# A change to a kernel

A Trainium2 kernel in Tile. Each change is traced through the code before it is run; then its result is given, and at the end why.

## The inputs

From the reference program:

~~~python
kernel_name = 'mk_conv_seq_d2_conv_nchw64_a5f704'
~~~

The reference program's inputs, by name, type and shape:

~~~text
x: float32 [8, 64, 64, 64]
L0_conv_wq: float32 [64, 64]
L0_conv_bq: float32 [64]
L0_conv_wk: float32 [64, 64]
L0_conv_bk: float32 [64]
L0_conv_wv: float32 [64, 64]
L0_conv_bv: float32 [64]
L1_conv_move1: float32 [1, 64, 1, 1]
L1_conv_w1: float32 [64, 64, 1, 1]
L1_conv_cb1: float32 [64]
L1_conv_gamma1: float32 [64]
L1_conv_beta1: float32 [64]
L1_conv_rm1: float32 [64]
L1_conv_rv1: float32 [64]
L1_conv_move3: float32 [1, 64, 1, 1]
L1_conv_w3: float32 [64, 64, 3, 3]
L1_conv_cb3: float32 [64]
L1_conv_gamma3: float32 [64]
L1_conv_beta3: float32 [64]
L1_conv_rm3: float32 [64]
L1_conv_rv3: float32 [64]
L1_conv_move5: float32 [1, 64, 1, 1]
L1_conv_w5: float32 [64, 64, 5, 5]
L1_conv_cb5: float32 [64]
L1_conv_gamma5: float32 [64]
L1_conv_beta5: float32 [64]
L1_conv_rm5: float32 [64]
L1_conv_rv5: float32 [64]
L1_conv_gw: float32 [64, 16]
L1_conv_gb: float32 [64]
~~~

## The kernel

This version passes the check below.

~~~python
from contextlib import ExitStack
import concourse.bass as bass
import concourse.tile as tile
from concourse import mybir
from concourse._compat import with_exitstack
from concourse.masks import make_identity
F32 = mybir.dt.float32
BF16 = mybir.dt.bfloat16
I32 = mybir.dt.int32
AF = mybir.ActivationFunctionType
ALU = mybir.AluOpType
AX = mybir.AxisListType
PSUM = bass.MemoryType.PSUM
P = 128
C = 64
HH = 64
N = HH * HH
KS = (1, 3, 5)
QB = 512
NQ = N // QB
NK = N // P
ROWS = QB // HH
H = C
BN_EPS = 1e-5
TAPS = [[(r, c) for r in range(k) for c in range(k)] for k in KS]
FIRST = [0, 1, 10, 35]
LOW, HIGH = 1e-20, 1e20
@with_exitstack
def conv_seq_kernel(ctx, tc, x, wq, wk, wv, vecs, w1, w3, w5, wtap, gw, out):
    nc = tc.nc
    n_pairs = x.shape[0] * x.shape[1] // P
    xf = x.rearrange("b c h w -> (b c) (h w)")
    of = out.rearrange("b c h w -> (b c) (h w)")
    img = [slice(0, C), slice(C, P)]
    cp = ctx.enter_context(tc.tile_pool(name="const", bufs=1))
    xp = ctx.enter_context(tc.tile_pool(name="xp", bufs=2))
    bp = ctx.enter_context(tc.tile_pool(name="blocks", bufs=10))
    ep = ctx.enter_context(tc.tile_pool(name="ep", bufs=4))
    fp = ctx.enter_context(tc.tile_pool(name="fp", bufs=1))
    sm = ctx.enter_context(tc.tile_pool(name="small", bufs=2))
    ps_s = ctx.enter_context(tc.tile_pool(name="ps_s", bufs=2, space=PSUM))
    ps_a = ctx.enter_context(tc.tile_pool(name="ps_a", bufs=1, space=PSUM))
    ps_m = ctx.enter_context(tc.tile_pool(name="ps_m", bufs=2, space=PSUM))
    def m_tile(name):
        return ps_m.tile([P, QB], F32, tag="m", name=name)
    def load_x(name, rows, queues=(nc.sync,)):
        xt = xp.tile([P, N], F32, tag="x", name=f"x_{name}")
        for c in range(4):
            cols = bass.ts(c, N // 4)
            queues[c % len(queues)].dma_start(out=xt[:, cols], in_=xf[rows, cols])
        return xt
    wq_s = cp.tile([P, P], F32, tag="wq", name="wq_s")
    wk_s = cp.tile([P, P], F32, tag="wk", name="wk_s")
    wv_s = cp.tile([P, P], F32, tag="wv", name="wv_s")
    gw_s = cp.tile([P, P], F32, tag="gw", name="gw_s")
    vec = cp.tile([P, 21], F32, tag="vec", name="vec")
    w_all = xp.tile([P, 35 * C], F32, tag="x", name="w_all")
    nc.scalar.dma_start(out=wq_s, in_=wq)
    nc.sync.dma_start(out=wk_s, in_=wk)
    xt = load_x("0", slice(0, P), (nc.sync, nc.scalar))
    nc.sync.dma_start(out=vec, in_=vecs)
    nc.scalar.dma_start(out=wv_s, in_=wv)
    w_tap = xp.tile([P, FIRST[3], C], F32, tag="v", name="w_tap")
    taps = [slice(0, C), slice(C, 10 * C), slice(10 * C, 35 * C)]
    for n in (2, 1, 0):
        for h in range(2):
            nc.sync.dma_start(
                out=w_all[img[h], taps[n]], in_=(w1, w3, w5)[n].rearrange("o i a b -> o (i a b)")
            )
    for h in range(2):
        nc.sync.dma_start(out=w_tap[img[h]], in_=wtap)
    nc.sync.dma_start(out=gw_s, in_=gw)
    move, cb, gamma = vec[:, 0:3], vec[:, 3:6], vec[:, 6:9]
    beta, rm, rv = vec[:, 9:12], vec[:, 12:15], vec[:, 15:18]
    bq_s, bv_s, gb_s = vec[:, 18:19], vec[:, 19:20], vec[:, 20:21]
    ones = cp.tile([P, P], F32, tag="ones", name="ones")
    nc.vector.memset(ones, 1.0)
    ident = cp.tile([P, P], F32, tag="ident", name="ident")
    make_identity(nc, ident)
    wu = cp.tile([P, P], F32, tag="wu", name="wu")
    nc.gpsimd.memset(wu, 0.0)
    fit = cp.tile([P, 2, n_pairs * (NQ + 1)], F32, tag="fit", name="fit")
    lim = cp.tile([P, 3], F32, tag="lim", name="lim")
    nc.vector.memset(lim[:, 0:1], -LOW)
    nc.vector.memset(lim[:, 1:2], HIGH)
    wt = cp.tile([P, FIRST[3], C], BF16, tag="wt", name="wt")
    pads = [k // 2 for k in KS]
    sy = [[]] + [
        [cp.tile([P, HH + k - 1, HH + k - 1], BF16, tag=f"s{k}{o}", name=f"s{k}{o}") for o in range(2)]
        for k in KS[1:]
    ]
    for t, pad in [(t, pad) for ts, pad in zip(sy, pads) for t in ts]:
        nc.gpsimd.memset(t[:, 0:pad, :], 0.0)
        nc.gpsimd.memset(t[:, HH + pad :, :], 0.0)
        nc.gpsimd.memset(t[:, pad : HH + pad, 0:pad], 0.0)
        nc.gpsimd.memset(t[:, pad : HH + pad, HH + pad :], 0.0)
    mm = cp.tile([P, P], F32, tag="mm", name="mm")
    kb = cp.tile([P, 1], F32, tag="kb", name="kb")
    bv2 = cp.tile([P, 1], F32, tag="bv2", name="bv2")
    ngb = cp.tile([P, 1], F32, tag="ngb", name="ngb")
    inv = cp.tile([P, 3], F32, tag="inv", name="inv")
    def warm(n):
        t = ps_s.tile([P, 2, QB], F32, tag="s", name="warm")[:, 0, :]
        for _ in range(n):
            nc.tensor.matmul(t[:, 0:P], ones, ones, start=True, stop=True)
    def projection():
        t = m_tile("mm_p")
        nc.tensor.matmul(t[:, 0:P], wq_s, wk_s, start=True, stop=True)
        nc.vector.tensor_copy(mm, t[:, 0:P])
    def key_bias():
        t = m_tile("kb_p")
        nc.tensor.matmul(t[:, 0:1], wk_s, bq_s, start=True, stop=True)
        nc.vector.tensor_copy(kb, t[:, 0:1])
    def vectors():
        nc.vector.tensor_scalar(inv, rv, BN_EPS, None, ALU.add)
        nc.vector.tensor_scalar(bv2, bv_s, 2.0, None, ALU.mult)
        nc.vector.tensor_scalar(ngb, gb_s, -1.0, None, ALU.mult)
        nc.scalar.activation(inv, inv, AF.Sqrt)
        nc.scalar.activation(lim[:, 2:3], ones[:, 0:1], AF.Exp)
    sf = cp.tile([P, 3], F32, tag="sf", name="sf")
    nm = cp.tile([P, 3], F32, tag="nm", name="nm")
    def weight_mean(n):
        one = slice(n, n + 1)
        nc.vector.tensor_reduce(nm[:, one], w_all[:, taps[n]], AX.X, ALU.add, negate=True)
        nc.vector.tensor_scalar(nm[:, one], nm[:, one], 1.0 / (C * KS[n] ** 2), None, ALU.mult)
    def weight_scale(n):
        one = slice(n, n + 1)
        nc.vector.tensor_reduce(
            sf[:, one], w_all[:, taps[n]], AX.X, ALU.add, apply_absolute_value=True
        )
        nc.vector.tensor_scalar(sf[:, one], sf[:, one], 1.0 / (C * KS[n] ** 2), None, ALU.mult)
    scale = cp.tile([P, 3], F32, tag="scale", name="scale")
    sh3 = cp.tile([P, 3], F32, tag="sh3", name="sh3")
    shift = cp.tile([P, 1], F32, tag="shift", name="shift")
    def norms():
        nc.vector.reciprocal(inv, inv)
        nc.vector.tensor_tensor(inv, inv, gamma, ALU.mult)
        nc.vector.tensor_tensor(scale, inv, sf, ALU.mult)
        nc.vector.tensor_tensor(sh3, cb, rm, ALU.subtract)
        nc.vector.tensor_tensor(sh3, sh3, inv, ALU.mult)
        nc.vector.tensor_tensor(sh3, sh3, beta, ALU.add)
        nc.vector.tensor_reduce(shift, sh3, AX.X, ALU.add)
    diag = cp.tile([C, 3, C], F32, tag="diag", name="diag")
    nmb = cp.tile([P, 3, C], F32, tag="nmb", name="nmb")
    def mean_rows():
        for n in range(3):
            nc.vector.tensor_scalar(diag[:, n, :], ident[0:C, 0:C], nm[0:C, n : n + 1], None, ALU.mult)
    def mean_rows_out():
        pm = m_tile("nmb_p")
        nc.tensor.matmul(
            pm[:, 0 : 3 * C], ones[0:C, :], diag.rearrange("p n c -> p (n c)"), start=True, stop=True
        )
        nc.vector.tensor_copy(nmb, pm[:, 0 : 3 * C].rearrange("p (n c) -> p n c", c=C))
    def centre(n):
        ws = w_tap[:, FIRST[n] : FIRST[n + 1], :]
        nc.vector.tensor_tensor(
            ws, ws, nmb[:, n : n + 1, :].broadcast_to([P, len(TAPS[n]), C]), ALU.add
        )
    def weight_signs(n):
        nc.scalar.activation(
            wt[:, FIRST[n] : FIRST[n + 1], :], w_tap[:, FIRST[n] : FIRST[n + 1], :], AF.Sign
        )
    class Pair:
        def __init__(self, name, xt):
            self.name, self.x = name, xt
            self.xs = sm.tile([P, 8], F32, tag="xs", name=f"xs_{name}")
            self.q, self.x2, self.s, self.y1, self.acc = {}, {}, {}, {}, {}
            self.es, self.r, self.joint = {}, {}, None
        def tile(self, pool, tag, i, shape=(P, QB), dtype=F32):
            return pool.tile(list(shape), dtype, tag=tag, name=f"{tag}_{self.name}_{i}")
        def mean_part(self, c, cols, scalar=False):
            if scalar:
                junk = ep.tile([P, N // 4], F32, tag="e", name=f"mean_{self.name}_{c}")
                nc.scalar.activation(
                    junk[:, 0 : cols.stop - cols.start],
                    self.x[:, cols],
                    AF.Identity,
                    accum_out=self.xs[:, c : c + 1],
                )
            else:
                nc.vector.tensor_reduce(self.xs[:, c : c + 1], self.x[:, cols], AX.X, ALU.add)
        def mean_scores(self, parts=4):
            xm = self.tile(sm, "xm", 0, (P, 1))
            nc.vector.tensor_reduce(xm, self.xs[:, 0:parts], AX.X, ALU.add)
            self.pm = m_tile(f"pm_{self.name}")
            nc.tensor.matmul(self.pm[:, 0:1], mm, xm, start=True, stop=True)
        def mean_scores_out(self):
            self.mx = self.tile(sm, "mx", 0, (P, 1))
            nc.vector.tensor_scalar(self.mx, self.pm[:, 0:1], 1.0 / N, None, ALU.mult)
            self.nmx = self.tile(sm, "nmx", 0, (P, 1))
            nc.vector.tensor_scalar(self.nmx, self.pm[:, 0:1], -1.0 / N, None, ALU.mult)
        def value_weights(self):
            self.v = self.tile(xp, "v", 0, (P, NK, P))
            wx = self.wx = self.tile(sm, "wx", 0, (P, C + 1))
            for b in range(2):
                nc.vector.tensor_copy(wx[img[b], 0:C], wv_s[img[b], img[b]])
            nc.vector.tensor_tensor(wx[:, C : C + 1], self.mx, kb, ALU.add)
        def values(self, g, unary=True):
            pv = ps_s.tile([P, 2, QB], F32, tag="s", name=f"pv_{self.name}_{g}")
            w = C + 1
            for i in range(4):
                for h in range(2):
                    for b in range(2):
                        nc.tensor.matmul(
                            pv[img[h], b, i * w : (i + 1) * w],
                            self.x[img[b], bass.ds((4 * g + i) * P + h * H, H)],
                            self.wx[img[b], :],
                            start=True,
                            stop=True,
                        )
            pvv = pv[:, :, 0 : 4 * w].rearrange("p b (t c) -> p b t c", c=w)
            nc.scalar.copy(
                self.v[:, 4 * g : 4 * g + 4, :].rearrange("p t (b c) -> p b t c", b=2),
                pvv[:, :, :, 0:C],
            )
            if unary:
                if g == 0:
                    self.eu = self.tile(sm, "eu", 0, (P, 2, NK))
                nc.scalar.activation(
                    self.eu[:, :, 4 * g : 4 * g + 4], pvv[:, :, :, C], AF.Exp
                )
        def unary_part(self, g):
            t = self.tile(sm, "cl", g)
            tv = t.rearrange("p (t b c) -> p b t c", b=2, c=C)
            nc.vector.tensor_tensor(
                tv,
                self.v[:, 4 * g : 4 * g + 4, :].rearrange("p t (b c) -> p b t c", b=2),
                self.eu[:, :, 4 * g : 4 * g + 4].unsqueeze(3).broadcast_to([P, 2, 4, C]),
                ALU.mult,
            )
            if g == 0:
                self.vu = t
            else:
                if g == 1:
                    old, self.vu = self.vu, self.tile(fp, "vu", 0)
                else:
                    old = self.vu
                nc.vector.tensor_tensor(self.vu, old, t, ALU.add)
        def unary_sum(self):
            su = self.tile(sm, "su2", 0, (P, 2))
            nc.vector.tensor_reduce(su, self.eu, AX.X, ALU.add)
            self.eub = self.tile(sm, "cl", "s")[:, 0:P]
            for b in range(2):
                nc.vector.tensor_scalar(self.eub[:, img[b]], ones[:, 0:C], su[:, b : b + 1], None, ALU.mult)
        def unary_end(self):
            po = self.po = m_tile(f"po_{self.name}")
            for t in range(4):
                nc.tensor.matmul(
                    po[:, 0:1], self.vu[:, bass.ts(t, P)], ones[:, 0:1], start=(t == 0), stop=(t == 3)
                )
            nc.tensor.matmul(po[:, 1:2], self.eub, ones[:, 0:1], start=True, stop=True)
        def unary_out(self):
            su = self.tile(sm, "su", 0, (P, 1))
            nc.vector.reciprocal(su, self.po[:, 1:2])
            self.check(su, n_pairs * NQ + int(self.name))
            self.ou = self.tile(sm, "ou", 0, (P, 1))
            nc.vector.scalar_tensor_tensor(self.ou, self.po[:, 0:1], su, bv2, ALU.mult, ALU.add)
        def shifted_unary(self):
            u = self.tile(sm, "u", 0, (P, 1))
            nc.vector.tensor_tensor(u, self.mx, kb, ALU.add)
            for b in range(2):
                nc.vector.tensor_scalar(wu[img[b], img[b]], ones[img[b], 0:C], u[img[b]], None, ALU.mult)
            us = self.tile(sm, "us", 0, (P, NQ))
            ux = self.tile(sm, "ux", 0, (P, NQ))
            um = self.tile(sm, "um", 0, (P, NQ))
            def logits(nb, again):
                pu = m_tile(f"pu_{self.name}_{nb}_{again}")
                nc.tensor.matmul(pu, wu, self.x[:, bass.ts(nb, QB)], start=True, stop=True)
                return pu
            for nb in range(NQ):
                nc.vector.tensor_reduce(um[:, nb : nb + 1], logits(nb, 0), AX.X, ALU.max)
            top = self.tile(sm, "top", 0, (P, 1))
            nc.vector.tensor_reduce(top, um, AX.X, ALU.max, negate=True)
            for nb in range(NQ):
                one = slice(nb, nb + 1)
                eu = self.tile(sm, "cl", f"e{nb}")
                nc.scalar.activation(eu, logits(nb, 1), AF.Exp, bias=top, accum_out=us[:, one])
                nc.vector.scalar_tensor_tensor(
                    eu, eu, 1.0, self.x[:, bass.ts(nb, QB)], ALU.mult, ALU.mult, accum_out=ux[:, one]
                )
            su = self.tile(sm, "su", 1, (P, 1))
            xu = self.tile(sm, "xu", 0, (P, 1))
            nc.vector.tensor_reduce(su, us, AX.X, ALU.add)
            nc.vector.tensor_reduce(xu, ux, AX.X, ALU.add)
            nc.vector.reciprocal(su, su)
            nc.vector.tensor_tensor(xu, xu, su, ALU.mult)
            po = m_tile(f"pw_{self.name}")
            nc.tensor.matmul(po[:, 0:1], wv_s, xu, start=True, stop=True)
            self.ou = self.tile(sm, "ou", 0, (P, 1))
            nc.vector.tensor_tensor(self.ou, po[:, 0:1], bv2, ALU.add)
        def check(self, r, i, sides=(0, 1)):
            w = r.shape[-1]
            for side in sides:
                junk = self.tile(sm, "ck", f"{i}_{side}", dtype=BF16)
                nc.scalar.activation(
                    junk[:, 0:w],
                    r,
                    AF.Sign,
                    bias=lim[:, side : side + 1],
                    scale=1.0 - 2.0 * side,
                    accum_out=fit[:, side, i : i + 1],
                )
        def query_tiles(self, qb, two=None):
            self.pq = (two or misc_banks)(f"pq_{self.name}_{qb}")
        def queries(self, qb, b):
            nc.tensor.matmul(
                self.pq[b][img[b], :],
                mm[img[b], img[b]],
                self.x[img[b], bass.ts(qb, QB)],
                start=True,
                stop=True,
            )
        def queries_out(self, qb):
            q = self.q[qb] = self.tile(sm, "q", qb)
            nc.vector.tensor_scalar(q[img[0]], self.pq[0][img[0]], self.mx[img[0]], None, ALU.subtract)
            nc.scalar.activation(q[img[1]], self.pq[1][img[1]], AF.Identity, bias=self.nmx[img[1]])
        def scores(self, qb, j, neg=None):
            ps = ps_s.tile([P, 2, QB], F32, tag="s", name=f"ps_{self.name}_{qb}_{j}")
            for h in range(2):
                for b in range(2):
                    nc.tensor.matmul(
                        ps[img[h], b, :],
                        self.x[img[b], bass.ds(j * P + h * H, H)],
                        self.q[qb][img[b], :],
                        start=True,
                        stop=neg is None,
                    )
            if neg is not None:
                for b in range(2):
                    nc.tensor.matmul(ps[:, b, :], ones[img[b], :], neg[img[b], :], start=False, stop=True)
            e = ep.tile([P, 2, QB], F32, tag="e", name=f"e_{self.name}_{qb}_{j}")
            nc.scalar.activation(e, ps, AF.Exp, scale=1.0 / 8.0)
            return e
        def weighted(self, qb, j, e):
            if j == 0:
                self.acc[qb] = ps_a.tile([P, 2, QB], F32, tag="acc", name=f"acc_{self.name}_{qb}")
            for b in range(2):
                for h in range(2):
                    nc.tensor.matmul(
                        self.acc[qb][img[b], h, :],
                        self.v[img[h], j, img[b]],
                        e[img[h], b, :],
                        start=(j == 0),
                        stop=(j == NK - 1),
                    )
        def summed(self, qb, j, e):
            if j == 0:
                self.first = e
            elif j == 1:
                self.es[qb] = self.tile(sm, "es", qb, (P, 2, QB))
                nc.vector.tensor_tensor(self.es[qb], self.first, e, ALU.add)
            else:
                nc.vector.tensor_tensor(self.es[qb], self.es[qb], e, ALU.add)
        def weighted_out(self, qb, parts=(slice(0, QB),)):
            acc = self.acc[qb]
            self.acc[qb] = self.tile(fp, "o", qb, (P, 2, QB))
            for c in parts:
                nc.scalar.copy(self.acc[qb][:, :, c], acc[:, :, c])
        def sums(self, qb):
            self.sums_p = m_tile(f"su_{self.name}_{qb}")
            es = self.es.pop(qb)
            for b in range(2):
                for h in range(2):
                    i = 2 * b + h
                    nc.tensor.matmul(
                        self.sums_p[32 * i : 32 * i + 32, 0 : QB // 2],
                        ones[:, 0:32],
                        es[:, b, bass.ts(h, QB // 2)],
                        start=True,
                        stop=True,
                        tile_position=(0, 32 * i),
                    )
        def reciprocals(self, qb, part):
            if part == 0:
                self.rc = self.tile(fp, "rc", qb, (P, QB // 2))
            c = bass.ts(part, P)
            nc.vector.reciprocal(self.rc[:, c], self.sums_p[:, c])
        def spread(self, qb):
            self.r[qb] = self.tile(fp, "r", qb)
            for b in range(2):
                for s in range(2):
                    for h in range(2):
                        i, o = C * b + 32 * h, C * b + 32 * s
                        nc.sync.dma_start(
                            out=self.r[qb][o : o + 32, bass.ts(h, QB // 2)], in_=self.rc[i : i + 32, :]
                        )
        def sums_wide(self, qb):
            self.sums_p = m_tile(f"su_{self.name}_{qb}")
            es = self.es.pop(qb)
            for b in range(2):
                nc.tensor.matmul(self.sums_p[img[b], :], ones[:, 0:C], es[:, b, :], start=True, stop=True)
        def reciprocals_wide(self, qb, cols):
            if cols.start == 0:
                self.r[qb] = self.tile(fp, "r", qb)
            for a in range(cols.start, cols.stop, P):
                c = slice(a, min(a + P, cols.stop))
                nc.vector.reciprocal(self.r[qb][:, c], self.sums_p[:, c])
        def added(self, qb, cols=slice(0, QB)):
            if cols.start == 0:
                self.x2[qb] = self.tile(bp, "x2", qb)
            acc = self.acc[qb]
            nc.vector.tensor_tensor(self.x2[qb][:, cols], acc[:, 0, cols], acc[:, 1, cols], ALU.add)
        def finish(self, qb, cols=slice(0, QB)):
            x2 = self.x2[qb][:, cols]
            nc.vector.tensor_tensor(x2, x2, self.r[qb][:, cols], ALU.mult)
            nc.vector.scalar_tensor_tensor(
                x2, x2, self.ou, self.x[:, bass.ts(qb, QB)][:, cols], ALU.add, ALU.add
            )
        def check_block(self, qb, side):
            self.check(self.rc, int(self.name) * NQ + qb, (side,))
        def join(self):
            y = [self.tile(sm, "cl", f"j{p}", (P, 2 * QB), BF16) for p in (P, C)]
            self.joint = y, self.tile(sm, "es", "j", (P, 2 * QB))
            for i in range(2):
                cols = bass.ts(i, QB)
                self.y1[NQ - 2 + i] = [t[:, cols] for t in y]
                self.s[NQ - 2 + i] = self.joint[1][:, cols]
        def signs(self, qb, r0=0, r1=ROWS):
            if qb not in self.y1:
                self.y1[qb] = [
                    sm.tile([p, QB], BF16, tag=f"y{p}", bufs=4, name=f"y{p}_{self.name}_{qb}")
                    for p in (P, C)
                ]
            y, cols = self.y1[qb], slice(r0 * HH, r1 * HH)
            nc.scalar.activation(y[0][:, cols], self.x2[qb][:, cols], AF.Sign, bias=move[:, 0:1])
            nc.sync.dma_start(out=y[1][img[0], cols], in_=y[0][img[1], cols])
        def signs_wide(self, qb, n, r0=0, r1=ROWS, queues=(nc.sync, nc.sync)):
            pad, w = pads[n], HH + KS[n] - 1
            rows = slice(qb * ROWS + r0 + pad, qb * ROWS + r1 + pad)
            nc.scalar.activation(
                sy[n][0][:, rows, pad : pad + HH],
                self.x2[qb][:, r0 * HH : r1 * HH].rearrange("p (h w) -> p h w", w=HH),
                AF.Sign,
                bias=move[:, n : n + 1],
            )
            for b in range(2):
                queues[b].dma_start(out=sy[n][1][img[1 - b], rows, :], in_=sy[n][0][img[b], rows, :])
        def rows(self, qb):
            return qb * ROWS, ROWS, self.y1[qb], qb
        def joint_rows(self, r0, r1, i):
            y = [t[:, r0 * HH : r1 * HH] for t in self.joint[0]]
            return N // HH - 2 * ROWS + r0, r1 - r0, y, NQ - 2 + i
        def conv_tap(self, rows, z, b, h, n, i, first, last):
            r0, nr, y, _ = rows
            if n == 0:
                data = y[b][img[0], :].rearrange("p (h w) -> p h w", w=HH)
            else:
                r, c = TAPS[n][i]
                data = sy[n][h ^ b][img[h], bass.ds(r0 + r, nr), c : c + HH]
            nc.tensor.matmul(
                z[n][h][img[b], 0 : nr * HH].rearrange("p (h w) -> p h w", w=HH),
                wt[img[h], FIRST[n] + i, :],
                data,
                start=first,
                stop=last,
            )
        def convs_out(self, rows, z, n):
            r0, nr, _, col = rows
            w = nr * HH
            qb, at = divmod(r0 * HH, QB)
            if n == 1:
                if qb not in self.s:
                    self.s[qb] = self.tile(bp, "sb", qb)
                if qb == 0:
                    self.gap = self.tile(sm, "gap", 0, (P, NQ + 1))
            s = self.s[qb]
            if self.joint is not None and qb >= NQ - 2:
                s, at = self.joint[1], at + (qb - NQ + 2) * QB
            s = s[:, at : at + w]
            if n == 1:
                nc.scalar.activation(s, z[1][0][:, 0:w], AF.Identity, bias=shift, scale=scale[:, 1:2])
                return
            for h in range(len(z[n])):
                gap = dict(accum_out=self.gap[:, col : col + 1]) if (n, h) == (2, 1) else {}
                nc.vector.scalar_tensor_tensor(
                    s, z[n][h][:, 0:w], scale[:, n : n + 1], s, ALU.mult, ALU.add, **gap
                )
        def gate_mean(self):
            self.ga = self.tile(sm, "ga", 0, (P, 1))
            some = NQ + (self.joint is not None)
            nc.vector.tensor_reduce(self.ga, self.gap[:, 0:some], AX.X, ALU.add)
        def gate(self):
            pg = m_tile(f"pg_{self.name}")
            nc.tensor.matmul(pg[:, 0:1], gw_s, self.ga, start=True, stop=True)
            self.gt = self.tile(sm, "gt", 0, (P, 1))
            nc.scalar.activation(self.gt, pg[:, 0:1], AF.Exp, bias=ngb, scale=-1.0 / N)
            nc.vector.tensor_scalar(self.gt, self.gt, 1.0, None, ALU.add)
            nc.vector.reciprocal(self.gt, self.gt)
        def store(self, qb, rows, queue=nc.sync):
            s = self.s.pop(qb)
            nc.vector.scalar_tensor_tensor(s, s, self.gt, self.x2.pop(qb), ALU.mult, ALU.add)
            queue.dma_start(out=of[rows, bass.ts(qb, QB)], in_=s)
    def mix(q, c, two1=None, two2=None):
        seqs = {}
        for b in range(2):
            own, copy = [], []
            if q is not None:
                own += ["q", None, None, None]
            if c is not None:
                t1, t3, t5 = [[(n, i) for i in range(KS[n] ** 2)] for n in range(3)]
                half0, half1 = (own, copy) if b == 0 else (copy, own)
                n0 = (35 + len(own)) // 2 - 10 - len(half0)
                early = max(7 - len(half0), 0) if q is not None else 0
                early = min(early, n0)
                half0 += t5[0:early] + t1 + t3 + t5[early:n0]
                half1 += t5[n0:]
            seqs[b, b], seqs[b, 1 - b] = own, copy
        if c is not None:
            p, rows = c
            z, name = {}, f"{p.name}_{rows[0]}"
            ones_ = two1(f"z01_{name}")
            z[0], z[1] = ones_[0:1], ones_[1:2]
        if q is not None:
            q[0].query_tiles(q[1])
        last = {}
        for key, seq in seqs.items():
            for at, t in enumerate(seq):
                if t not in ("q", None):
                    last[key, t[0]] = at
        begun = set()
        for at in range(max(len(seq) for seq in seqs.values())):
            for (b, h), seq in sorted(seqs.items(), key=lambda item: (item[0][0] != item[0][1], item[0])):
                t = seq[at] if at < len(seq) else None
                if t is None:
                    continue
                if t == "q":
                    q[0].queries(q[1], b)
                    continue
                n, i = t
                if n == 2 and n not in z:
                    z[n] = two2(f"z2_{name}")
                p.conv_tap(rows, z, b, h, n, i, (b, h, n) not in begun, at == last[(b, h), n])
                begun.add((b, h, n))
            if q is not None and at == 3:
                q[0].queries_out(q[1])
            if c is not None and at == max(last[(b, 0), 1] for b in range(2)):
                p.convs_out(rows, z, 1)
                p.convs_out(rows, z, 0)
        if c is not None:
            p.convs_out(rows, z, 2)
    def banks(pool, tag):
        def two(name):
            t = pool.tile([P, 2, QB], F32, tag=tag, name=name)
            return [t[:, 0, :], t[:, 1, :]]
        return two
    quarters = [slice(c * N // 4, (c + 1) * N // 4) for c in range(4)]
    acc_banks, score_banks = banks(ps_a, "acc"), banks(ps_s, "s")
    def misc_banks(name):
        return [m_tile(f"{name}_{h}") for h in range(2)]
    def rows_of(pr):
        return slice(pr * P, (pr + 1) * P)
    def attend(pairs):
        pending = None
        n_blocks = n_pairs * NQ
        def block(g):
            return pairs[g // NQ], g % NQ
        def rows(g):
            return pairs[g // NQ], pairs[g // NQ].rows(g % NQ)
        def plan(g):
            at = {}
            def put(i, f, *a):
                at.setdefault(i, []).append((f, a))
            pr, qb = divmod(g, NQ)
            def nx():
                return pairs[pr + 1]
            if g >= 1:
                p, b = block(g - 1)
                put(0, p.weighted_out, b)
            if qb == 3 and pr >= 1:
                put(0, pairs[pr - 1].gate)
            if qb == 4 and pr + 1 < n_pairs:
                put(0, lambda: nx().mean_scores())
                put(0, lambda: nx().mean_scores_out())
                put(1, lambda: nx().value_weights())
            if qb == 0 and pr >= 1 or g == 1:
                put(0, pairs[g // NQ].unary_end)
                put(0, pairs[g // NQ].unary_out)
            if g == 2:
                put(0, mean_rows_out)
            def both():
                q = block(g + 1) if g + 1 < n_blocks else None
                mix(q, rows(g - 3) if g >= 3 else None, acc_banks, score_banks)
            put(0, both)
            if g >= 1:
                put(0, p.sums, b)
                for part in range(2):
                    put(4 + 2 * part, p.reciprocals, b, part)
                put(7, p.spread, b)
                put(8, p.check_block, b, 0)
                put(10, p.check_block, b, 1)
                put(10, p.added, b)
                put(12, p.finish, b)
                put(15, p.signs_wide, b, 2)
                put(17, p.signs_wide, b, 1)
                put(19, p.signs, b)
            if qb == 2 and pr >= 1:
                put(20, pairs[pr - 1].gate_mean)
            if qb == 3 and pr >= 1:
                for i in range(NQ):
                    put(3 + 3 * i, pairs[pr - 1].store, i, rows_of(pr - 1))
            if g == 0:
                for i in range(NQ):
                    put(max(4 * i - 1, 0), pairs[0].values, i)
                    put(4 * i + 1, pairs[0].unary_part, i)
                put(31, pairs[0].unary_sum)
                for i, n in enumerate((2, 1, 0)):
                    put(8 + 8 * i, weight_mean, n)
                    put(12 + 8 * i, weight_scale, n)
            if g == 1:
                put(10, norms)
                put(11, mean_rows)
            if g == 2:
                for n in range(3):
                    put(12 + 5 * n, centre, n)
                    put(14 + 5 * n, weight_signs, n)
            if pr + 1 < n_pairs:
                if qb == 2:
                    def begin():
                        pairs[pr + 1] = Pair(str(pr + 1), load_x(str(pr + 1), rows_of(pr + 1)))
                    put(1, begin)
                if qb == 3:
                    for c in range(4):
                        put(14 + 4 * c, lambda c=c: nx().mean_part(c, quarters[c]))
                if qb >= 4:
                    for h in range(2):
                        i = 2 * (qb - 4) + h
                        put(14 + 8 * h, lambda i=i: nx().values(i))
                        put(17 + 8 * h, lambda i=i: nx().unary_part(i))
                    if qb == NQ - 1:
                        put(28, lambda: nx().unary_sum())
            if g == n_blocks - 1:
                put(1, pairs[-1].join)
                put(22, lambda: mix(None, rows(n_blocks - 3), misc_banks, score_banks))
                put(27, lambda: mix(None, (pairs[-1], pairs[-1].joint_rows(0, 6, 0)), misc_banks, score_banks))
            return at
        for g in range(n_blocks):
            pr, qb = divmod(g, NQ)
            at = plan(g)
            p = pairs[pr]
            for j in range(NK):
                new = (p, qb, j, p.scores(qb, j))
                if pending is not None:
                    pending[0].weighted(*pending[1:])
                    pending[0].summed(*pending[1:])
                for f, a in at.pop(j, ()):
                    f(*a)
                pending = new
            assert not at, at.keys()
        pending[0].weighted(*pending[1:])
        pending[0].summed(*pending[1:])
        p, b = pairs[-1], NQ - 1
        parts = [(0, 5), (5, ROWS)]
        p.weighted_out(b, [slice(r0 * HH, r1 * HH) for r0, r1 in parts])
        p.sums_wide(b)
        warm(26)
        for r0, r1 in parts:
            cols = slice(r0 * HH, r1 * HH)
            p.added(b, cols)
            p.reciprocals_wide(b, cols)
            p.finish(b, cols)
            for n in (2, 1):
                p.signs_wide(b, n, r0, r1, (nc.sync, nc.gpsimd))
            p.signs(b, r0, r1)
        p.check(p.r[b], n_blocks - 1)
        mix(None, (p, p.joint_rows(6, 11, 1)), acc_banks, score_banks)
        mix(None, (p, p.joint_rows(11, 16, 2)), misc_banks, score_banks)
        p.gate_mean()
        p.gate()
        for i in range(NQ):
            p.store(i, rows_of(n_pairs - 1), nc.sync if i % 2 == 0 else nc.scalar)
    with tc.manual_schedule():
        first = Pair("0", xt)
        warm(6)
        projection()
        vectors()
        for c in range(3):
            first.mean_part(c, quarters[c], c == 1)
        for c in range(2):
            first.mean_part(3 + c, slice(N * (6 + c) // 8, N * (7 + c) // 8), c == 1)
        first.query_tiles(0, score_banks)
        for b in range(2):
            first.queries(0, b)
        warm(20)
        first.mean_scores(5)
        first.mean_scores_out()
        first.queries_out(0)
        key_bias()
        first.value_weights()
        attend([first] + [None] * (n_pairs - 1))
    nb_ = sm.tile([P, 1], F32, tag="nb", name="nb")
    nc.vector.tensor_reduce(nb_, fit, AX.XY, ALU.add)
    nc.vector.tensor_scalar(nb_, nb_, n_pairs * (NQ * QB + 2.0) + QB, None, ALU.is_equal)
    pb = m_tile("pb")
    nc.tensor.matmul(pb[:, 0:1], ones, nb_, start=True, stop=True)
    good = sm.tile([P, 1], I32, tag="good", name="good")
    nc.vector.tensor_copy(good, pb[:, 0:1])
    n_good = nc.values_load(good[0:1, 0:1])
    with tc.If(n_good < P):
        neg = sm.tile([P, QB], F32, tag="neg", bufs=1, name="neg")
        nc.vector.memset(neg, 0.0)
        with tc.For_i(0, n_pairs * P, P) as row:
            rows = bass.ds(row, P)
            p = Pair("g", load_x("g", rows))
            for c in range(4):
                p.mean_part(c, quarters[c])
            p.mean_scores()
            p.mean_scores_out()
            p.value_weights()
            p.shifted_unary()
            for g in range(NQ):
                p.values(g, unary=False)
            for qb in range(NQ):
                mix((p, qb), None)
                for h in range(QB // P):
                    part = sm.tile([P, 2, NQ], F32, tag="part", name=f"part_{qb}_{h}")
                    for kb_ in range(NQ):
                        ps = ps_s.tile([P, 2, QB], F32, tag="s", name=f"px_{qb}_{h}_{kb_}")
                        for b in range(2):
                            nc.tensor.matmul(
                                ps[:, b, :],
                                p.q[qb][img[b], bass.ts(h, P)],
                                p.x[img[b], bass.ts(kb_, QB)],
                                start=True,
                                stop=True,
                            )
                        nc.vector.tensor_reduce(part[:, :, kb_], ps, AX.X, ALU.max)
                    nm = sm.tile([P, 2], F32, tag="nmx", name=f"nmx_{qb}_{h}")
                    nc.vector.tensor_reduce(nm, part, AX.X, ALU.max, negate=True)
                    pn = m_tile(f"pn_{qb}_{h}")
                    for b in range(2):
                        nc.tensor.matmul(
                            pn[C * b : C * b + 1, 0:P], nm[:, b : b + 1], ident, start=True, stop=True
                        )
                        nc.vector.tensor_copy(
                            neg[C * b : C * b + 1, bass.ts(h, P)], pn[C * b : C * b + 1, 0:P]
                        )
                for j in range(NK):
                    e = p.scores(qb, j, neg)
                    p.weighted(qb, j, e)
                    p.summed(qb, j, e)
                p.weighted_out(qb)
                p.sums_wide(qb)
                p.reciprocals_wide(qb, slice(0, QB))
                p.added(qb)
                p.finish(qb)
            for qb in range(NQ):
                for n in (1, 2):
                    p.signs_wide(qb, n)
            for qb in range(NQ):
                p.signs(qb)
                mix(None, (p, p.rows(qb)), acc_banks, score_banks)
            p.gate_mean()
            p.gate()
            for qb in range(NQ):
                p.store(qb, rows)
def kernel(**inputs):
    import numpy as np
    import concourse.bacc as bacc
    from concourse.bass_utils import run_bass_kernel_spmd
    def twice(w):
        a, b = w.shape
        z = np.zeros((2 * a, 2 * b), w.dtype)
        z[:a, :b] = w
        z[a:, b:] = w
        return z
    def conv(name):
        return np.asarray(inputs["L1_conv_" + name])
    lin = {n: np.asarray(inputs["L0_conv_" + n]) for n in ("wq", "wk", "wv", "bq", "bv")}
    groups = 4
    cg = C // groups
    order = np.arange(C).reshape(cg, groups).T.reshape(C)
    gw, gb = conv("gw"), conv("gb")
    gate_w = np.zeros((C, C), gw.dtype)
    for new, old in enumerate(order):
        g = old // cg
        gate_w[g * cg : (g + 1) * cg, new] = gw[old]
    cols = [conv(f"{n}{k}").reshape(C) for n in ("move", "cb", "gamma", "beta", "rm", "rv") for k in KS]
    cols += [lin["bq"], lin["bv"], gb[order]]
    vecs = np.stack(cols, axis=1)
    wtap = np.concatenate(
        [conv(f"w{k}").transpose(1, 2, 3, 0).reshape(C, k * k, C) for k in KS], axis=1
    )
    arrays = {
        "x": np.asarray(inputs["x"]),
        "wq": twice(lin["wq"]),
        "wk": twice(lin["wk"]),
        "wv": twice(lin["wv"].T),
        "vecs": np.concatenate([vecs, vecs], axis=0),
        "w1": conv("w1"),
        "w3": conv("w3"),
        "w5": conv("w5"),
        "wtap": wtap,
        "gw": twice(gate_w),
    }
    arrays = {f"in_{n}": np.ascontiguousarray(a) for n, a in arrays.items()}
    nc = bacc.Bacc("TRN2", target_bir_lowering=False, num_devices=1)
    args = [
        nc.dram_tensor(n, a.shape, mybir.dt.from_np(a.dtype), kind="ExternalInput").ap()
        for n, a in arrays.items()
    ]
    res = nc.dram_tensor("out", arrays["in_x"].shape, F32, kind="ExternalOutput").ap()
    with tile.TileContext(nc) as tc:
        conv_seq_kernel(tc, *args, res)
    r = run_bass_kernel_spmd(nc, [arrays], core_ids=[0])
    return r.results[0]["out"]
~~~

## The check

Each version is built for the chip and then run in the instruction-level simulator with its race detector on. The run must end, and the outputs must be finite and agree with the reference within bounds. A version can fail by a data race, a semaphore race, a deadlock, NaN or inf, wrong values, a read of memory that it has not written, or a refusal by the build. The simulator fills memory that was never written with NaN and refuses most reads of bytes that still belong to an earlier tile. Tile gives a tile its slot at its first write; tiles of one tag take their slots in the order in which the code first writes them, while other ready work may be reordered; a deadlock over slots is found when the kernel is built. The race detector takes semaphore waits and drains, with what follows from them, as order. Queue order serves between TensorE's matmuls and transposes, except in the row-tile case below; on another engine it does not order a compute instruction's write after an earlier compute instruction's read, whatever the distance. It also counts as data races, when nothing orders them, two engines on one PSUM bank and 32-partition quadrant, reads included; two matmuls from different row tiles of one tiling mode into one bank and quadrant; and two Pool instructions in which different Q7 cores both read or both write the same 16 partitions, the cores being counted from each operand's start partition. A wait on an engine's compute instruction covers its earlier compute instructions. Most reads of SBUF or PSUM bytes last written under another tensor's name are refused, padding included.

## Change 1, to the kernel above

~~~diff
--- before.py
+++ after.py
@@ -57,8 +57,8 @@
     w_all = xp.tile([P, 35 * C], F32, tag="x", name="w_all")
     nc.scalar.dma_start(out=wq_s, in_=wq)
     nc.sync.dma_start(out=wk_s, in_=wk)
+    nc.scalar.dma_start(out=vec, in_=vecs)
     xt = load_x("0", slice(0, P), (nc.sync, nc.scalar))
-    nc.sync.dma_start(out=vec, in_=vecs)
     nc.scalar.dma_start(out=wv_s, in_=wv)
     w_tap = xp.tile([P, FIRST[3], C], F32, tag="v", name="w_tap")
     taps = [slice(0, C), slice(C, 10 * C), slice(10 * C, 35 * C)]
@@ -458,7 +458,7 @@
             r0, nr, _, col = rows
             w = nr * HH
             qb, at = divmod(r0 * HH, QB)
-            if n == 1:
+            if n == 0:
                 if qb not in self.s:
                     self.s[qb] = self.tile(bp, "sb", qb)
                 if qb == 0:
@@ -467,8 +467,8 @@
             if self.joint is not None and qb >= NQ - 2:
                 s, at = self.joint[1], at + (qb - NQ + 2) * QB
             s = s[:, at : at + w]
-            if n == 1:
-                nc.scalar.activation(s, z[1][0][:, 0:w], AF.Identity, bias=shift, scale=scale[:, 1:2])
+            if n == 0:
+                nc.scalar.activation(s, z[0][0][:, 0:w], AF.Identity, bias=shift, scale=scale[:, 0:1])
                 return
             for h in range(len(z[n])):
                 gap = dict(accum_out=self.gap[:, col : col + 1]) if (n, h) == (2, 1) else {}
@@ -490,7 +490,7 @@
             s = self.s.pop(qb)
             nc.vector.scalar_tensor_tensor(s, s, self.gt, self.x2.pop(qb), ALU.mult, ALU.add)
             queue.dma_start(out=of[rows, bass.ts(qb, QB)], in_=s)
-    def mix(q, c, two1=None, two2=None):
+    def mix(q, c, one=None, two=None):
         seqs = {}
         for b in range(2):
             own, copy = [], []
@@ -502,14 +502,12 @@
                 n0 = (35 + len(own)) // 2 - 10 - len(half0)
                 early = max(7 - len(half0), 0) if q is not None else 0
                 early = min(early, n0)
-                half0 += t5[0:early] + t1 + t3 + t5[early:n0]
+                half0 += t5[0:early] + t3[0:3] + t1 + t3[3:] + t5[early:n0]
                 half1 += t5[n0:]
             seqs[b, b], seqs[b, 1 - b] = own, copy
         if c is not None:
             p, rows = c
             z, name = {}, f"{p.name}_{rows[0]}"
-            ones_ = two1(f"z01_{name}")
-            z[0], z[1] = ones_[0:1], ones_[1:2]
         if q is not None:
             q[0].query_tiles(q[1])
         last = {}
@@ -527,17 +525,19 @@
                     q[0].queries(q[1], b)
                     continue
                 n, i = t
-                if n == 2 and n not in z:
-                    z[n] = two2(f"z2_{name}")
+                if n not in z:
+                    z[n] = (one_bank, one, two)[n](f"z{n}_{name}")
                 p.conv_tap(rows, z, b, h, n, i, (b, h, n) not in begun, at == last[(b, h), n])
                 begun.add((b, h, n))
             if q is not None and at == 3:
                 q[0].queries_out(q[1])
-            if c is not None and at == max(last[(b, 0), 1] for b in range(2)):
-                p.convs_out(rows, z, 1)
-                p.convs_out(rows, z, 0)
+            for n in range(2):
+                if c is not None and at == max(last[(b, 0), n] for b in range(2)):
+                    p.convs_out(rows, z, n)
         if c is not None:
             p.convs_out(rows, z, 2)
+    def one_bank(name):
+        return [m_tile(name)]
     def banks(pool, tag):
         def two(name):
             t = pool.tile([P, 2, QB], F32, tag=tag, name=name)
@@ -630,8 +630,8 @@
                         put(28, lambda: nx().unary_sum())
             if g == n_blocks - 1:
                 put(1, pairs[-1].join)
-                put(22, lambda: mix(None, rows(n_blocks - 3), misc_banks, score_banks))
-                put(27, lambda: mix(None, (pairs[-1], pairs[-1].joint_rows(0, 6, 0)), misc_banks, score_banks))
+                put(22, lambda: mix(None, rows(n_blocks - 3), one_bank, score_banks))
+                put(27, lambda: mix(None, (pairs[-1], pairs[-1].joint_rows(0, 6, 0)), one_bank, score_banks))
             return at
         for g in range(n_blocks):
             pr, qb = divmod(g, NQ)
@@ -662,8 +662,8 @@
                 p.signs_wide(b, n, r0, r1, (nc.sync, nc.gpsimd))
             p.signs(b, r0, r1)
         p.check(p.r[b], n_blocks - 1)
-        mix(None, (p, p.joint_rows(6, 11, 1)), acc_banks, score_banks)
-        mix(None, (p, p.joint_rows(11, 16, 2)), misc_banks, score_banks)
+        mix(None, (p, p.joint_rows(6, 11, 1)), one_bank, score_banks)
+        mix(None, (p, p.joint_rows(11, 16, 2)), acc_banks, score_banks)
         p.gate_mean()
         p.gate()
         for i in range(NQ):
@@ -672,9 +672,10 @@
         first = Pair("0", xt)
         warm(6)
         projection()
+        first.mean_part(0, quarters[0])
         vectors()
-        for c in range(3):
-            first.mean_part(c, quarters[c], c == 1)
+        first.mean_part(1, quarters[1], True)
+        first.mean_part(2, quarters[2])
         for c in range(2):
             first.mean_part(3 + c, slice(N * (6 + c) // 8, N * (7 + c) // 8), c == 1)
         first.query_tiles(0, score_banks)
~~~

### Trace

1. The diff, hunk by hunk.
 - Hunk 1: the `vec` load moves from the sync queue to the scalar queue, ahead of `load_x`; const tag `vec`, [128, 21].
 - Hunks 2 and 3: in `convs_out`, the branch that creates `s` and `gap`, and the `Identity` activation that starts `s`, move from n == 1 to n == 0; source `z[0][0]`, scale column 0.
 - Hunk 4: `mix` parameters become `one`, `two`.
 - Hunk 5: `half0` order becomes early t5, three t3 taps, t1, the other t3 taps, the rest of t5; the shared `ones_` tile with `ones_[0:1]`, `ones_[1:2]` goes.
 - Hunk 6: each `z[n]` is made on first use from `(one_bank, one, two)[n]`; `convs_out` runs separately for n = 0 and 1; `one_bank` returns one tile of tag `m`.
 - Hunks 7 and 8: the tail mixes pass `one_bank`, `one_bank`, `one_bank`, `acc_banks`.
 - Hunk 9: `mean_part(0)` goes before `vectors()`, the other two after it.

2. `vec` load. The first readers are `vectors()` (`rv`, `bv_s`, `gb_s`) and later `key_bias` (`bq_s`). The tile is written once, in a bufs=1 pool with its own tag, and Tile puts a wait on the DMA before each reader. Only the queue and the place in the issue order change, and the Trainium skill says DMAs from SP and ACT run on the same 16 engines. Closed by the sole writer `nc.scalar.dma_start(out=vec, in_=vecs)`.

3. Early mean parts. `mean_part(0)` writes `xs[:, 0:1]` on VectorE, `mean_part(1, ..., True)` writes `xs[:, 1:2]` on ScalarE, and parts 2, 3, 4 fill the rest. `mean_scores(5)` reads columns 0 to 4 afterwards. All five are still issued before it, and `vectors()` shares no tile with them, so the order change is harmless.

4. Tap order in `mix` with a query (g = 3). For b = 0, `own` is half0 and starts with four entries: n0 = 39 // 2 - 10 - 4 = 5, early = min(3, 5) = 3. The list is q and three Nones at 0..3, t5 at 4..6, t3 at 7..9, t1 at 10, t3 at 11..16, then two t5 taps. For b = 1, half0 is `copy`, empty: n0 = 19 - 10 = 9, early = 7, so t5 at 0..6, t3 at 7..9, t1 at 10, t3 at 11..16, two t5 taps. Thus `last[(b, 0), 0]` is 10 and `last[(b, 0), 1]` is 16 for both b. The n = 0 output runs after position 10 and the n = 1 output after 16, so `s` is started before it is added to. With q None both n0 are 17 // 1 halves aside: 35 // 2 - 10 = 7, early 0, t3 at 0..2, t1 at 3, t3 at 4..9; the same order holds.

5. Which h gets which n? For b = 0, `half0, half1 = own, copy`, and for b = 1 `copy, own`; with `seqs[b, b], seqs[b, 1 - b] = own, copy`, half0 is key (0, 0) and (1, 0). So half0 is always h = 0. t1 and t3 go only to half0; half1 gets `t5[n0:]` alone. `conv_tap` writes `z[n][h]`, hence n = 0 and n = 1 write `z[0][0]` and `z[1][0]` only.

6. Slots of tag `m` at g = 3. Two slots; `query_tiles` takes both, first written at position 0. `queries_out` reads them at position 3. `z[0]` is first written at position 10, after that release is in program order. `p.sums` takes a later `m` tile once the mix is emitted. Could a deadlock arise? No: each wait is on an instruction that precedes it in the code, `q[0].queries_out(q[1])` for this one.

7. Slots of tags `acc` and `s`. `weighted_out` of block 2 is issued at slot 0 before `both`, and copies the `acc` tile away. `z[1]` from `acc_banks` is first written at position 7, so it takes the single `acc` slot after that copy. The next attention `acc` is first written by `weighted(qb, 0, ...)` at j = 1, after the whole mix. `z[2]` takes a score slot at position 0, as before. No cycle.

8. Length of each `z` list. `one_bank` returns `[m_tile(name)]`, length 1. `acc_banks` returns `[t[:, 0, :], t[:, 1, :]]`, length 2, from one [128, 2, 512] tile. The call in `both` is unchanged: `mix(q, rows(g - 3) if g >= 3 else None, acc_banks, score_banks)`. So `one` is `acc_banks` and `z[1]` has length 2, with no slice; the removed line `z[0], z[1] = ones_[0:1], ones_[1:2]` was what had cut it to one entry.

9. Does `convs_out` for n = 1 look at the second entry? The early return is now under `if n == 0:`. For n = 1 the code reaches `for h in range(len(z[n])):` with length 2. Trip h = 0 adds `z[1][0][:, 0:512]`, written by nine t3 taps per image half. Trip h = 1 adds `z[1][1][:, 0:512]`, bank 1 of the `z1` tile. By step 5 no matmul of this tile writes that bank.

10. What sits in that bank at g = 3? The slot's former holder is `acc_0_2`, whose `weighted` matmuls wrote both h halves. The bytes are last written under that tile's name, and the `z1` tile has written only its bank 0. The VectorE read is thus of bytes that belong to an earlier tile, which the check refuses. It is ordered after the old tile's readers, since the h = 0 matmuls waited for the slot, so no race precedes it. Had it been allowed, stale attention sums would have been added to the convolution.

11. Can g = 3 be skipped? `n_pairs * NQ` is at least 8, so block 3 is always executed in `attend`, long before the final If. Nothing in blocks 0 to 2 uses `z`, because c is None there and `convs_out` is guarded by `if c is not None`.

12. The tail calls. Those with `one_bank` give `z[1]` length 1 and two `m` tiles per mix, which fit two slots: the sums tile's last reader is the second reciprocal part at slot 6, before slots 22 and 27. The `joint_rows(11, 16, 2)` mix with `acc_banks` has the step 9 defect again, as does the loop in the If body.

13. Operand legality elsewhere. `bias=shift` and `scale=scale[:, 0:1]` are [128, 1] SBUF pointers produced by `norms` at g = 1, and the activation reads one PSUM bank. The `scalar_tensor_tensor` has one PSUM tensor input and one in SBUF, as the Trainium skill's limit of one PSUM tensor input for VectorE requires.

14. Weighing. Building has no cycle or illegal operand in the printed lines. The first fault on every schedule should be the h = 1 trip of `convs_out(rows, z, 1)` at block 3, reading bank 1 of a tile that only ever wrote bank 0. The forecast is a refused read of another tile's data, with wrong values as the less likely label.

Verdict before the run: it reads memory that it has not written, or goes out of bounds (chance of passing: 3 in 100).

### Result

The version read memory that it had not written, or went out of bounds.

~~~text
RuntimeError: Attempt to read data for psum tensor z1_0_0_1741 (id: 128) accessed memory that's potentially conflicting with
  - acc_0_2_1291 (line 336, id: 93)
~~~

## Trying a fix

Steps 9 and 10 found it: z1_0_0_1741 (id 128) is block 3's `z[1]`, and acc_0_2_1291 (id 93) the slot's former holder. A repair can cut `z[1]` to one bank; cutting where `mix` makes it also covers the last tail mix and the If body.

~~~diff
--- before.py
+++ after.py
@@ -527,5 +527,5 @@
                 n, i = t
                 if n not in z:
-                    z[n] = (one_bank, one, two)[n](f"z{n}_{name}")
+                    z[n] = (one_bank, one, two)[n](f"z{n}_{name}")[0 : max(n, 1)]
                 p.conv_tap(rows, z, b, h, n, i, (b, h, n) not in begun, at == last[(b, h), n])
                 begun.add((b, h, n))
~~~

The slice leaves `z[0]` and `z[1]` one bank each and `z[2]` two, so the h loop reads only banks that matmuls wrote. No tile, slot or byte is added. A hidden second fault could sit in the new rotation of tag `m`, yet `queries_out` precedes the first write of `z[0]`, and every other reader precedes the write that reuses its slot. A pass is likely. Chance of passing: 93 in 100.

The patched version passed the check.

The pass confirms that cutting `z[1]` to one entry ends the refused read, and that no second fault showed in the rotation of tag `m`; the patched version was not run on a chip. It is a cure: the stale trip no longer exists, no wait is added, and no part of the change is given up. Cutting the list is not the only repair: by the code, a loop in `convs_out` bounded at one entry for n = 1 would skip the same read. No run tested the other hunks alone, and none printed shows the fallback loop being executed.

## Why change 1 failed

The rule that decides is the checker's: most reads of SBUF or PSUM bytes last written under another tensor's name are refused, this VectorE read among them. Before the change, `z[0], z[1] = ones_[0:1], ones_[1:2]` left one entry each, and n = 1 returned before the loop. A chip would be harmed (not run): by the code, VectorE would add block 2's attention sums, scaled, into `s`, which `store` writes out.

The trace in hindsight. Steps 8 and 9 decided it: the length-2 list, then the loop over both entries. Step 10 named the former holder. Recounted, step 4's figures hold: with a query n0 is 5 and 9, early 3 and 7, and the last n = 0 and n = 1 positions are 10 and 16 for both b; without one, n0 is 7. The further sites in step 12 get the same slice in the patched version. Its pass bears out the build and order checks of steps 2, 3, 6 and 7 in the simulator, for the blocks that were run.

To carry over. When a change drops a slice of a list of tile views, or moves its consumer into a loop over the list's length, count the entries each caller's allocator returns and check that the tile's own writes cover everything the loop reads.
